# A change to a kernel

A Trainium2 kernel in raw Bass. Each change is traced through the code before it is run; then its result is given, and at the end why.

## The inputs

From the reference program:

~~~python
kernel_name = 'mk_decoder_postln_d1_seqx_r4_5ae26f'
~~~

The reference program's inputs, by name, type and shape:

~~~text
x: float32 [16, 112, 256]
ctx_768: float32 [16, 375, 192]
L0_attn_Wq: float32 [256, 256]
L0_attn_Wk: float32 [256, 64]
L0_attn_Wv: float32 [256, 64]
L0_attn_Wo: float32 [256, 256]
L0_xattn_Wq: float32 [256, 1024]
L0_xattn_Wk: float32 [192, 1024]
L0_xattn_Wv: float32 [192, 1024]
L0_xattn_Wout: float32 [1024, 256]
L0_xattn_bout: float32 [256]
L0_ffn_W1: float32 [1024, 256]
L0_ffn_b1: float32 [1024]
L0_ffn_W2: float32 [256, 1024]
L0_ffn_b2: float32 [256]
~~~

## The kernel

This version passes the check below. Parts that the changes do not touch are left out, as marked.

~~~python
from contextlib import ExitStack
import concourse.bass as bass
from concourse import mybir
F32 = mybir.dt.float32
F16 = mybir.dt.float16
ALU = mybir.AluOpType
ACT = mybir.ActivationFunctionType
AX = mybir.AxisListType
P = 128
NB, T, D = 16, 112, 256
NT = NB * T
NH_S, NG, DH_S = 16, 4, 16
NJ = NH_S // NG
DPAD = 32
SC, CD = 375, 192
NKEY = NB * SC
NH, DH = 8, 128
# ... lines 18 to 20 left out
WSCALE = 32.0
KT = 125
NKT = NKEY // KT
GT = 4
NGRP = NKT // GT
QB = 256
NQB = NT // QB
QT = QB // P
KC = 500
NKC = NKEY // KC
QC = 448
NQC = NT // QC
VW = 2 * DH + 1
KPAD = 16
SIM_SCALE = 1.5 * DH ** -0.5
LIFT = 5.545177444479562 / SIM_SCALE
WA_Q, WA_K, WA_V = 0, NJ * P, NJ * P + P
WA_N = WA_V + NG * DH_S
CH = 1000
def build(nc, xT, x, WA, Wo, ctxT, Wq, Wk, Wv, Wout, bout, W1T, b1, W2T, b2, o_dram, out):
    with ExitStack() as top:
        def sb(stack, name, shape, dt):
            return stack.enter_context(nc.sbuf_tensor(name, shape, dt))
        def sem(name):
            return top.enter_context(nc.semaphore(name))
        def credit(eng, s, n):
            eng.sem_inc(s, n)
        psum = top.enter_context(nc.psum_tensor("psum", [P, 8, 512], F32))
# ... lines 49 to 59 left out
        def counted(eng, start, end, step):
            return eng.Fori(start, end - step + 1, step)
# ... lines 62 to 68 left out
        def layer_norm(tag, to_dram=False):
# ... lines 70 to 72 left out
            with nc.Block() as block:
                @block.vector
                def _(v):
# ... lines 76 to 83 left out
                    def low(b, r):
                        v.wait_ge(s_hi, b + r + 1)
                        v.tensor_tensor(yT_lo[:, :, bass.ds((b + r) * T, T)],
                                        psum[:, r, 0:2 * T].rearrange("p (k t) -> p k t", k=2),
                                        yT_hi[:, :, bass.ds((b + r) * T, T)],
                                        ALU.subtract).then_inc(s_lo, 1)
                    def normalise(b):
                        for r in range(2):
# ... lines 92 to 96 left out
                            v.tensor_scalar(norm_buf[r][:, :], res[:, b + r, :], meanvar[:, b + r, 0:1],
                                            rstd[:, bass.ds(b + r, 1)], ALU.subtract, ALU.mult).then_inc(s_n, 1)
# ... lines 99 to 110 left out
                def _(a):
                    a.wait_ge(s_agg, NB + 1)
                    a.activation(rstd[:, :], rstd[:, :], ACT.Sqrt).then_inc(s_sq, 1)
                    if not to_dram:
                        with counted(a, 0, NB, 2) as b:
                            for r in range(2):
                                a.wait_ge(s_t, b + r + 3)
                                a.activation(yT_hi[:, :, bass.ds((b + r) * T, T)],
                                             psum[:, r, 0:2 * T].rearrange("p (k t) -> p k t", k=2),
                                             ACT.Copy).then_inc(s_hi, 1)
# ... lines 121 to 130 left out
                def _(pe):
# ... lines 132 to 134 left out
                    with counted(pe, 0, NB, 2) as b:
                        for r in range(2):
                            pe.wait_ge(s_n, b + r + 1)
                            pe.wait_ge(s_lo, b + r + 1)
# ... lines 139 to 141 left out
                            mm.then_inc(s_t, 1)
                @block.sync
                def _(sp):
# ... lines 145 to 148 left out
                    with counted(sp, 0, NB, 2) as b:
                        for r in range(2):
                            sp.wait_ge(s_n, b + r + 1)
                            sp.dma_start(out[bass.ds((b + r) * T, T), :], norm_buf[r][:, :]).then_inc(
# ... lines 153 to 155 left out
        with ExitStack() as ab:
# ... lines 157 to 161 left out
            wkv = {n: [sb(ab, f"w{n}_{part}", [P, INNER], F16) for part in ("hi", "lo", "s_hi", "s_lo")]
                   for n in "kv"}
            with ExitStack() as pa:
# ... lines 165 to 173 left out
                q_hi = sb(pa, "q_hi", [P, NJ, NT], F16)
# ... lines 175 to 183 left out
                s_x, s_wa, s_wo, s_res = sem("a_x"), sem("a_wa"), sem("a_wo"), sem("a_res")
                s_stage = [sem(f"a_stage{r}") for r in range(2)]
                s_staged = sem("a_staged")
                s_const, s_g, s_prep, s_split = sem("a_const"), sem("a_g"), sem("a_prep"), sem("a_split")
                s_pj, s_ph, s_pl = sem("a_pj"), sem("a_ph"), sem("a_pl")
                (s_s, s_mx, s_sub, s_exp, s_T, s_ptc, s_av, s_rd, s_nrm, s_at, s_atc, s_wop, s_add, s_bn) = [
                    sem("a_" + n) for n in ("s", "mx", "sub", "exp", "T", "ptc", "av", "rd", "nrm", "at",
# ... lines 191 to 199 left out
                with nc.Block() as block:
# ... lines 201 to 212 left out
                    def _(g):
# ... lines 214 to 223 left out
                        for i, task in enumerate(tasks):
# ... lines 225 to 241 left out
                            elif i == 3:
                                hi, lo = [w[:, :, :].rearrange("p h n -> p (h n)") for w in (wout_hi, wout_lo)]
                                run(g.tensor_copy(hi, flat))
                                run(g.tensor_tensor(lo, flat, hi, ALU.subtract))
                            else:
                                c0 = (i - 4) * CH
                                hi, lo, s = [t[:, c0:c0 + CH] for t in (ctx_hi, ctx_lo, ctx_s)]
# ... lines 249 to 255 left out
                    def _(pe):
                        pe.wait_ge(s_split, 4)
                        with pe.Fori(0, NQC) as c:
                            cols = bass.ds(c * QC, QC)
                            for j in range(NJ + 1):
                                pe.wait_ge(s_pl, c * 9 + (j + 1 if j < NJ else 8))
                                w = slice(WA_Q + j * P, WA_Q + (j + 1) * P)
                                for n, (k, wt, xt) in enumerate([(k, wt, xt) for k in range(2) for wt, xt in (
                                        (wa_hi, yT_hi), (wa_hi, yT_lo), (wa_lo, yT_hi))]):
                                    mm = pe.matmul(psum[:, j, 0:QC], lhsT=wt[:, k, w], rhs=xt[:, k, cols],
                                                   start=(n == 0), stop=(n == 5))
                                mm.then_inc(s_pj, 1)
                            pe.wait_ge(s_pl, c * 9 + 9)
                            for i in range(QC // T):
                                for n, (k, wt, xt) in enumerate([(k, wt, xt) for k in range(2) for wt, xt in (
                                        (wa_hi, yT_hi), (wa_hi, yT_lo), (wa_lo, yT_hi))]):
                                    mm = pe.matmul(psum[0:T, 5, i * 64:(i + 1) * 64],
                                                   lhsT=xt[:, k, bass.ds(c * QC + i * T, T)],
                                                   rhs=wt[:, k, WA_V:WA_N], start=(n == 0), stop=(n == 5))
                            mm.then_inc(s_pj, 1)
# ... lines 276 to 278 left out
                        def scores(b, r):
                            u = b * 2 + r
                            pe.wait_ge(s_sub, u + 1)
                            tok = bass.ds(b * T, T)
                            for jj in range(2):
                                j = 2 * r + jj
                                for n, (q, k) in enumerate(((q_hi, kb_hi), (q_hi, kb_lo), (q_lo, kb_hi))):
                                    mm = pe.matmul(psum[0:T, j, 0:NG * T].rearrange("p (g t) -> p g t", g=NG),
                                                   lhsT=q[:, j, tok], rhs=k[:, :, tok],
                                                   start=(n == 0), stop=(n == 2))
                            mm.then_inc(s_s, 1)
                        def transposes(b, r):
# ... lines 291 to 293 left out
                            for hh in range(8):
                                mm = pe.transpose(psum[0:T, 4 + hh // 4, (hh % 4) * T:(hh % 4 + 1) * T],
                                                  prob[r][:, hh, :], ident[0:T, 0:T])
                            mm.then_inc(s_T, 1)
                        def weighted_v(b, r):
# ... lines 299 to 301 left out
                            for hh in range(8):
                                mm = pe.matmul(psum[0:T, 6, hh * (DH_S + 1):(hh + 1) * (DH_S + 1)],
                                               lhsT=probT[r][:, hh, :], rhs=vs[:, b, hh % NG, :],
                                               start=True, stop=True)
                            mm.then_inc(s_av, 1)
                        def att_transposes(b):
                            pe.wait_ge(s_nrm, b * 2 + 3)
                            pe.wait_ge(s_add, b + 1)
                            for k in range(2):
                                mm = pe.transpose(psum[:, 7, k * T:(k + 1) * T], att[:, k * P:(k + 1) * P],
                                                  ident[0:T, 0:T])
                            mm.then_inc(s_at, 1)
                        def project(b):
                            pe.wait_ge(s_atc, b + 1)
                            for k in range(2):
                                mm = pe.matmul(psum[0:T, 7, D:2 * D], lhsT=attT[:, k, :], rhs=wo32[:, k, :],
                                               start=(k == 0), stop=(k == 1))
                            mm.then_inc(s_wop, 1)
# ... lines 320 to 341 left out
                    def _(a):
                        with a.Fori(0, NQC) as c:
                            cols = bass.ds(c * QC, QC)
                            for j in range(NJ):
                                a.wait_ge(s_pj, c * 6 + j + 1)
                                a.activation(q_hi[:, j, cols], psum[:, j, 0:QC], ACT.Copy,
                                             scale=1 / WSCALE).then_inc(s_ph, 1)
                            a.wait_ge(s_pj, c * 6 + NJ + 1)
                            a.wait_ge(s_prep, 2)
                            for g in range(NG):
                                rows32 = slice(g * DPAD, (g + 1) * DPAD)
                                a.activation(kb_hi[rows32, g, cols], psum[rows32, NJ, 0:QC], ACT.Copy,
                                             scale=1 / WSCALE).then_inc(s_ph, 1)
                        def exps(b, r):
                            u = b * 2 + r
                            a.wait_ge(s_sub, u + 3)
                            a.wait_ge(s_T, u + 1)
                            a.activation(prob[r][:, :, :], shifted[r][:, :, :], ACT.Exp,
                                         scale=DH_S ** -0.5).then_inc(s_exp, 1)
                        def copy_probT(b, r):
                            u = b * 2 + r
                            a.wait_ge(s_T, u + 3)
                            a.wait_ge(s_av, u + 1)
# ... lines 365 to 387 left out
                    def _(v):
# ... lines 389 to 402 left out
                        with v.Fori(0, NQC) as c:
                            cols = bass.ds(c * QC, QC)
                            for j in range(NJ):
                                v.wait_ge(s_ph, c * 8 + j + 1)
                                v.scalar_tensor_tensor(q_lo[:, j, cols], psum[:, j, 0:QC], 1 / WSCALE,
                                                       q_hi[:, j, cols], ALU.mult, ALU.subtract).then_inc(s_pl, 1)
                            for g in range(NG):
                                rows32 = slice(g * DPAD, (g + 1) * DPAD)
# ... lines 411 to 415 left out
                            v.tensor_scalar(vs[:, bass.ds(c * 4, 4), :, 0:DH_S],
                                            psum[0:T, 5, 0:256].rearrange("p (b g d) -> p b g d", b=4, g=NG),
                                            1 / WSCALE, None, ALU.mult).then_inc(s_pl, 1)
                        def shift(b, r):
                            u = b * 2 + r
                            sc = psum[0:T, 2 * r:2 * r + 2, 0:4 * T].rearrange("p c (h t) -> p c h t", h=4)
                            v.wait_ge(s_s, u + 1)
                            v.wait_ge(s_exp, u + 1)
                            v.tensor_reduce(mx[r][:, :].rearrange("p (c h) -> p c h", c=2), sc, AX.X,
                                            ALU.max).then_inc(s_mx, 1)
                            v.wait_ge(s_mx, u + 1)
                            for c in range(2):
                                ins = v.tensor_tensor(
                                    shifted[r][:, 4 * c:4 * c + 4, :],
                                    psum[0:T, 2 * r + c, 0:4 * T].rearrange("p (h t) -> p h t", h=4),
                                    mx[r][:, 4 * c:4 * c + 4].unsqueeze(2).broadcast_to([T, 4, T]), ALU.subtract)
                            ins.then_inc(s_sub, 1)
                        def normalise(b, r):
                            u = b * 2 + r
                            av = psum[0:T, 6, 0:8 * (DH_S + 1)].rearrange("p (h w) -> p h w", h=8)
                            v.wait_ge(s_av, u + 3)
                            v.reciprocal(rden[:, :], av[:, :, DH_S]).then_inc(s_rd, 1)
# ... lines 438 to 440 left out
                            for jj in range(2):
                                ins = v.tensor_tensor(
                                    heads[:, 2 * r + jj, :, :], av[:, 4 * jj:4 * jj + 4, 0:DH_S],
                                    rden[:, 4 * jj:4 * jj + 4].unsqueeze(2).broadcast_to([T, 4, DH_S]), ALU.mult)
                            ins.then_inc(s_nrm, 1)
# ... lines 446 to 451 left out
                        def batch(b, first=False, last=False):
                            shift(b, 1)
# ... lines 454 to 456 left out
                            if not last:
                                shift(b + 1, 0)
                            normalise(b, 1)
                        credit(v, s_sub, 2)
                        credit(v, s_nrm, 1)
                        credit(v, s_add, 1)
                        v.wait_ge(s_res, 16)
                        shift(0, 0)
                        batch(0, first=True)
                        with v.Fori(1, NB - 1) as b:
                            batch(b)
                        batch(NB - 1, last=True)
                        residual(NB - 1)
            layer_norm("ln1_")
            with ExitStack() as pb:
                k_hi = sb(pb, "k_hi", [P, 2, NKEY + KPAD], F16)
                k_lo = sb(pb, "k_lo", [P, 2, NKEY + KPAD], F16)
                v_all = sb(pb, "v_all", [P, NKT, VW], F16)
                q_hi = sb(pb, "qx_hi", [P, 2, QB], F16)
                q_lo = sb(pb, "qx_lo", [P, 2, QB], F16)
                shifted = [sb(pb, f"sx{r}", [P, GT, QB], F32) for r in range(2)]
                e32 = [sb(pb, f"e32_{r}", [P, GT, QB], F32) for r in range(2)]
                e_hi = [sb(pb, f"e_hi{r}", [P, GT, QB], F16) for r in range(2)]
                e_lo = [sb(pb, f"e_lo{r}", [P, GT, QB], F16) for r in range(2)]
                part_max = sb(pb, "part_max", [P, QT, NKC], F32)
                row_max = sb(pb, "row_max", [P, QT], F32)
# ... lines 483 to 499 stand in the diff
                    def __init__(self, banks=(0, 0), parts=0):
                        self.banks, self.parts = list(banks), parts
                        self.more, self.more_parts = [0, 0], 0
                    def bank(self, i):
                        self.more[i] += 1
                        return self.banks[i] + self.more[i]
                    def part(self):
                        self.more_parts += 1
                        return self.parts + self.more_parts
                    def counts(self):
                        return self.banks, self.parts, list(self.more), self.more_parts
                    def rewind(self, counts):
                        self.banks, self.parts, self.more, self.more_parts = counts
                    def skip(self, banks, parts):
                        self.banks = [self.banks[i] + banks[i] for i in range(2)]
                        self.parts = self.parts + parts
                def block_turns(h, qb, kind):
                    mid, parts = (MID, MID_PARTS) if kind in ("k", "v") else (MID7, 1)
# ... lines 518 to 578 stand in the diff
                with nc.Block() as block:
                    @block.tensor
                    def _(pe):
                        def scores(f, step, hp, np_, r):
                            pe.wait_ge(s_sub, f + 1)
                            for i in range(GT):
                                keys = bass.ds((step * GT + i) * KT, P)
                                for n, (k, q) in enumerate(((k_hi, q_hi), (k_hi, q_lo), (k_lo, q_hi))):
                                    mm = pe.matmul(psum[:, 2 * r + i // 2, (i % 2) * QB:(i % 2 + 1) * QB],
                                                   lhsT=k[:, hp, keys], rhs=q[:, np_, :],
                                                   start=(n == 0), stop=(n == 2))
                            mm.then_inc(s_qk, 1)
                        def attend(f, step, r, first=False, last=False):
                            pe.wait_ge(s_lo, f + 3)
                            for i in range(GT):
                                for t in range(QT):
                                    start, stop = first and i == 0, last and i == GT - 1
                                    hi, lo = (e_hi, VW), (e_lo, DH + 1)
                                    for n, (e, w) in enumerate((lo, hi) if stop else (hi, lo)):
                                        mm = pe.matmul(psum[:, 4 + t, 0:w], lhsT=e[r][0:KT, i, t * P:(t + 1) * P],
                                                       rhs=v_all[0:KT, step * GT + i, 0:w],
                                                       start=start and n == 0, stop=stop and n == 1)
                            mm.then_inc(s_av, 1)
                        def side(turns, task, h, n, k0, q0):
                            what, i, index = task
                            pe.wait_ge(s_free[i], turns.bank(i))
                            hd = bass.ds(h * DH, DH)
                            bank = psum[:, 6 + i, :]
                            if what == "q":
                                for x, (k, w, y) in enumerate([(k, w, y) for k in range(2) for w, y in (
                                        (wq_hi, yT_hi), (wq_hi, yT_lo), (wq_lo, yT_hi))]):
                                    mm = pe.matmul(bank[:, 0:QB], lhsT=w[:, k, hd], rhs=y[:, k, bass.ds(q0, QB)],
                                                   start=(x == 0), stop=(x == 5))
                            elif what == "k":
                                whi, wlo, wshi, wslo = wkv["k"]
                                for x, (w, y) in enumerate(((whi, ctx_hi), (whi, ctx_lo), (wlo, ctx_hi),
                                                            (wshi, ctx_s), (wslo, ctx_s))):
                                    mm = pe.matmul(bank[:, 0:KC], lhsT=w[:, hd],
                                                   rhs=y[:, bass.ds((k0 + index) * KC, KC)],
                                                   start=(x == 0), stop=(x == 4))
                            elif what == "v":
                                whi, wlo, wshi, wslo = wkv["v"]
                                for g in range(GT):
                                    keys = bass.ds((index * GT + g) * KT, P)
                                    for x, (y, w) in enumerate(((ctx_hi, whi), (ctx_hi, wlo), (ctx_lo, whi),
                                                                (ctx_s, wshi), (ctx_s, wslo))):
# ... lines 625 to 632 stand in the diff
                                               start=True, stop=True)
                            mm.then_inc(s_full[i], 1)
                        def block_steps(h, qb, kind):
# ... lines 636 to 645 stand in the diff
                                    if kind:
                                        scores(f0 + s + 2, s + 2 - NGRP, h1 & 1, (n + 1) & 1, r)
                                else:
                                    scores(f0 + s + 2, s + 2, h & 1, n & 1, r)
                                sides(between)
                                first = isinstance(s, int) and s == 0
                                if first:
                                    pe.wait_ge(s_oev, n + 1)
                                attend(f0 + s, s, r, first, isinstance(s, int) and s == NGRP - 1)
                                sides(after)
                            walk(pe, turns, kind, step)
                        credit(pe, s_av, 2)
                        pe.wait_ge(s_init, 4)
                        start_tasks(pe, side)
                        for i in range(2):
                            pe.wait_ge(s_free[i], START[i] + (1 if i else 0))
                        scores(0, 0, 0, 0, 0)
                        scores(1, 1, 0, 0, 1)
# ... lines 664 to 684 stand in the diff
                        exps(1, 1)
                        with a.Fori(0, NH * NQB - 1) as n:
                            block_steps(n, NGRP + 2)
# ... lines 688 to 697 stand in the diff
                                    max_b[0:KT, :].unsqueeze(1).broadcast_to([KT, 2, QB]), ALU.subtract)
                            ins.then_inc(s_sub, 1)
                        def split(turns, dst_hi, dst_lo, src):
                            v.tensor_scalar(dst_hi, src, 1 / WSCALE, None, ALU.mult).then_inc(s_part, 1)
                            v.wait_ge(s_part, turns.part())
                            return v.scalar_tensor_tensor(dst_lo, src, 1 / WSCALE, dst_hi, ALU.mult, ALU.subtract)
                        def side(turns, task, h, n, k0, q0):
                            what, i, index = task
                            number = turns.bank(i)
                            bank = psum[:, 6 + i, :]
                            if what in "qkv":
                                v.wait_ge(s_full[i], number)
                            if what == "q":
                                ins = split(turns, q_hi[:, n & 1, :], q_lo[:, n & 1, :], bank[:, 0:QB])
                            elif what == "k":
                                cols = bass.ds((k0 + index) * KC, KC)
                                ins = split(turns, k_hi[:, h & 1, cols], k_lo[:, h & 1, cols], bank[:, 0:KC])
                            elif what == "v":
                                tiles4 = bass.ds(index * GT, GT)
                                ins = split(turns, v_all[0:KT, tiles4, 0:DH], v_all[0:KT, tiles4, DH + 1:VW],
# ... lines 718 to 725 stand in the diff
                                v.tensor_reduce(row_max[:, :], part_max[:, :, :], AX.X, ALU.max).then_inc(s_rm, 1)
                                v.wait_ge(s_rm, n + 1)
                                v.tensor_tensor(diag[:, :].rearrange("p (t q) -> p t q", t=QT),
                                                ident[:, :].unsqueeze(1).broadcast_to([P, QT, P]),
                                                row_max[:, :].unsqueeze(2).broadcast_to([P, QT, P]),
                                                ALU.mult).then_inc(s_dg, 1)
                                v.wait_ge(s_full[i], number)
                                ins = v.tensor_scalar(max_b[:, :], bank[:, 0:QB], -LIFT, None, ALU.add)
                            ins.then_inc(s_free[i], 1)
                            if what == "b":
                                v.wait_ge(s_free[i], number + 1)
                        def block_steps(h, qb, kind):
                            n = h * NQB + qb
                            f0 = n * NGRP
                            turns = block_turns(h, qb, kind)
# ... lines 741 to 754 stand in the diff
                        for i in range(2):
                            credit(v, s_free[i], 1)
                        for t in (k_hi, k_lo):
                            v.memset(t[:, :, NKEY:NKEY + KPAD], 0.0).then_inc(s_init, 1)
                        v.memset(v_all[:, :, DH:DH + 1], 1.0).then_inc(s_init, 1)
                        v.memset(part_max[:, :, :], 0.0).then_inc(s_init, 1)
                        v.wait_ge(s_init, 4)
                        start_tasks(v, side)
                        shift(0, 0)
                        shift(1, 1)
                        heads(v, block_steps)
                    @block.gpsimd
                    def _(g):
                        credit(g, s_lo, 2)
                        with counted(g, 0, NH * HG, 2) as f:
                            for r in range(2):
                                g.wait_ge(s_hi, f + (r + 3))
                                g.tensor_tensor(e_lo[r][0:KT, :, :], e32[r][0:KT, :, :], e_hi[r][0:KT, :, :],
                                                ALU.subtract).then_inc(s_lo, 1)
                    @block.sync
                    def _(sp):
                        credit(sp, s_od, 16)
                        with sp.Fori(0, NH) as h:
                            with sp.Fori(0, NQB) as qb:
                                sp.wait_ge(s_oev, h * NQB + qb + 2)
                                sp.dma_start(o_dram[bass.ds(qb * QB, QB), bass.ds(h * VW, VW)].rearrange(
                                    "(t p) w -> p t w", p=P), o_buf[:, :, :]).then_inc(s_od, 16)
                        sp.wait_ge(s_od, NH * NQB * 16 + 16)
        with ExitStack() as cd:
# ... lines 784 to 788 left out
            with ExitStack() as pc:
                w32 = [sb(pc, f"w32_{i}", [P, 2 * FF], F32) for i in range(2)]
                below = [sb(pc, f"below{i}", [P, 2 * FF], F32) for i in range(2)]
                scale, above_of, below_of = [sb(pc, n, [P, 2], F32) for n in ("scale", "above_of", "below_of")]
                sum_p = sb(pc, "sum_p", [P, 2], F32)
                raw = [sb(pc, f"raw{r}", [T, NH, VW], F32) for r in range(2)]
                o_sum = [sb(pc, f"o_sum{r}", [T, NH, DH], F32) for r in range(2)]
                rden = [sb(pc, f"rden_c{r}", [T, NH], F32) for r in range(2)]
                oT_hi = [sb(pc, f"oT_hi{r}", [P, NH, T], F16) for r in range(2)]
                oT_lo = [sb(pc, f"oT_lo{r}", [P, NH, T], F16) for r in range(2)]
                s_w, s_bias, s_b1, s_b2 = sem("c_w"), sem("c_bias"), sem("c_b1"), sem("c_b2")
                s_raw = [sem(f"c_raw{r}") for r in range(2)]
                (s_below, s_ab, s_tot, s_t, s_seed, s_rd, s_sum, s_on, s_tr, s_hi, s_lo, s_wp, s_add, s_bn) = [
                    sem("c_" + n) for n in ("below", "ab", "tot", "t", "seed", "rd", "sum", "on", "tr", "hi", "lo",
                                            "wp", "add", "bn")]
                with nc.Block() as block:
                    @block.sync
                    def _(sp):
                        def load_raw(b):
                            for r in range(2):
                                sp.wait_ge(s_on, b + (r + 1))
                                sp.dma_start(raw[r][:, :, :].rearrange("p h w -> p (h w)"),
                                             o_dram[bass.ds((b + r) * T, T), :]).then_inc(s_raw[r], 16)
# ... lines 812 to 819 left out
                        with counted(sp, 2, NB, 2) as b:
# ... lines 821 to 842 left out
                    def _(v):
# ... lines 844 to 848 left out
                        def thresholds():
# ... lines 850 to 853 left out
                            v.tensor_scalar(above_of[:, :], scale[:, :], 0.5, None, ALU.mult).then_inc(s_t, 1)
                            v.tensor_scalar(below_of[:, :], scale[:, :], -0.5, None, ALU.mult).then_inc(s_t, 1)
# ... lines 856 to 869 left out
                        def low(b, r):
                            v.wait_ge(s_hi, b + (r + 1))
                            v.tensor_tensor(oT_lo[r][:, :, :].rearrange("p (c h) t -> p c (h t)", c=2),
                                            psum[:, 2 * r:2 * r + 2, 0:4 * T],
                                            oT_hi[r][:, :, :].rearrange("p (c h) t -> p c (h t)", c=2),
                                            ALU.subtract).then_inc(s_lo, 1)
# ... lines 876 to 902 left out
                    def _(a):
                        with counted(a, 0, NB, 2) as b:
                            for r in range(2):
                                a.wait_ge(s_tr, b + (r + 3))
                                a.wait_ge(s_wp, b + (r + 1))
                                a.activation(oT_hi[r][:, :, :].rearrange("p (c h) t -> p c (h t)", c=2),
                                             psum[:, 2 * r:2 * r + 2, 0:4 * T], ACT.Copy).then_inc(s_hi, 1)
                    @block.tensor
                    def _(pe):
                        def transposes(b):
                            for r in range(2):
                                pe.wait_ge(s_on, b + (r + 3))
                                pe.wait_ge(s_lo, b + (r + 1))
                                for h in range(NH):
                                    mm = pe.transpose(psum[:, 2 * r + h // 4, (h % 4) * T:(h % 4 + 1) * T],
                                                      o_sum[r][:, h, :], ident[0:T, 0:T])
                                mm.then_inc(s_tr, 1)
                        def project(b):
                            for r in range(2):
                                pe.wait_ge(s_lo, b + (r + 3))
                                pe.wait_ge(s_add, b + (r + 1))
                                for n, (h, o, w) in enumerate([(h, o, w) for h in range(NH) for o, w in (
                                        (oT_hi, wout_hi), (oT_hi, wout_lo), (oT_lo, wout_hi))]):
                                    mm = pe.matmul(psum[0:T, 4 + r, 0:D], lhsT=o[r][:, h, :], rhs=w[:, h, :],
                                                   start=(n == 0), stop=(n == 3 * NH - 1))
                                mm.then_inc(s_wp, 1)
# ... lines 929 to 939 left out
            with ExitStack() as pd:
# ... lines 941 to 943 left out
                (s_f1, s_ge, s_hh, s_hl, s_f2, s_seed, s_add, s_bn) = [
                    sem("d_" + n) for n in ("f1", "ge", "hh", "hl", "f2", "seed", "add", "bn")]
                NF, NI = FF // P, QC // T
                with nc.Block() as block:
                    @block.tensor
                    def _(pe):
                        credit(pe, s_f2, NI)
                        with pe.Fori(0, NQC) as c:
                            cols = bass.ds(c * QC, QC)
                            for f in range(NF):
                                pe.wait_ge(s_ge, c * NF + f + 1)
                                for n, (k, y) in enumerate([(k, y) for k in range(2) for y in (yT_hi, yT_lo)]):
                                    mm = pe.matmul(psum[:, f % 4, 0:QC], lhsT=w1t[:, k, f * P:(f + 1) * P],
                                                   rhs=y[:, k, cols], start=(n == 0), stop=(n == 3))
                                mm.then_inc(s_f1, 1)
                            pe.wait_ge(s_hl, c * NF + NF + 2)
                            for i in range(NI):
                                pe.wait_ge(s_add, c * NI + i + 1)
                                for n, (f, y) in enumerate([(f, y) for f in range(NF) for y in (hT_hi, hT_lo)]):
                                    mm = pe.matmul(psum[0:T, 4 + i, 0:D], lhsT=y[:, f, i * T:(i + 1) * T],
                                                   rhs=w2t[:, f, :], start=(n == 0), stop=(n == 2 * NF - 1))
                                mm.then_inc(s_f2, 1)
# ... lines 966 to 1026 left out
~~~

## The check

Each version is built for the chip and then run in the instruction-level simulator with its race detector on. The run must end, and the outputs must be finite and agree with the reference within bounds. A version can fail by a data race, a semaphore race, a deadlock, NaN or inf, wrong values, a read of memory that it has not written, or a refusal by the build. The simulator fills memory that was never written with NaN and refuses most reads of bytes that still belong to an earlier tile.

## Change 1, to the kernel above

~~~diff
--- before.py
+++ after.py
@@ -483,17 +483,17 @@
                 diag = sb(pb, "diag", [P, QB], F32)
                 max_b = sb(pb, "max_b", [P, QB], F32)
                 o_buf = sb(pb, "o_buf", [P, QT, VW], F32)
-                (s_init, s_part, s_qk, s_sub, s_e, s_hi, s_lo, s_av, s_oev, s_od, s_rm, s_dg) = [
-                    sem("b_" + n) for n in ("init", "part", "qk", "sub", "e", "hi", "lo", "av", "oev",
+                (s_init, s_part, s_qk, s_sub, s_hi, s_lo, s_av, s_oev, s_od, s_rm, s_dg) = [
+                    sem("b_" + n) for n in ("init", "part", "qk", "sub", "hi", "lo", "av", "oev",
                                             "od", "rm", "dg")]
                 s_full = [sem(f"b_full{i}") for i in range(2)]
                 s_free = [sem(f"b_free{i}") for i in range(2)]
                 HG = NQB * NGRP
                 LAST_QB = NQB - 1
-                START, START_PARTS = (26, 24), 1 + NKC + NGRP
-                MID, MID_PARTS = (15, 13), 3
-                ENDING, ENDING_PARTS = (20, 18), 1 + NGRP
-                MID7 = (14, 12)
+                START, START_PARTS = (27, 24), 2 + NKC + NGRP
+                MID, MID_PARTS = (16, 12), 3
+                ENDING, ENDING_PARTS = (17, 21), 1 + NGRP
+                MID7 = (16, 10)
                 HEAD = [LAST_QB * MID[i] + ENDING[i] for i in range(2)]
                 HEAD_PARTS = LAST_QB * MID_PARTS + ENDING_PARTS
                 class Turns:
@@ -518,61 +518,59 @@
                     return Turns([START[i] + h * HEAD[i] + qb * mid[i] for i in range(2)],
                                  START_PARTS + h * HEAD_PARTS + qb * parts)
                 def walk(eng, turns, kind, step):
-                    def m(bank, piece):
-                        return [("m", bank, piece)]
+                    def pieces(s):
+                        if not kind:
+                            return [], []
+                        early = isinstance(s, int)
+                        banks = (0, 1) if (early and s == 0) or (kind == "v" and not (early and s == 1)) else (1, 0)
+                        if early:
+                            three = [("m", bank, (x % 2, x // 2)) for x, bank in enumerate(banks + (0,), 3 * s)]
+                            return three[:2], three[2:]
+                        return [("m", bank, (t, s + 2)) for t, bank in enumerate(banks)], []
                     def v(bank, tile_group):
                         return [("v", bank, tile_group)] if kind == "v" else []
-                    q, spread = [("q", 0, 0)], [("b", 0, 0)]
-                    if kind == "v":
-                        early = [(q, [], v(1, 0)), (m(0, 0), m(1, 0), v(0, 1)),
-                                 (m(1, 1), m(0, 1), v(1, 2)), (m(0, 2), m(1, 2), v(0, 3))]
-                    elif kind == "k":
-                        early = [(q, [("k", 1, 0)], []), ([("k", 0, 1)], m(1, 0), m(0, 0)),
-                                 (m(1, 1), m(0, 1), []), (m(1, 2), m(0, 2), [])]
-                    else:
-                        early = [(q, [], []), ([], m(0, 0), m(1, 0)),
-                                 (m(0, 1), m(1, 1), []), (m(0, 2), m(1, 2), [])]
+                    def k(chunk):
+                        return [("k", 1, chunk)] if kind == "k" else []
                     for s in range(4):
-                        step(s, s % 2, *(early[s] if kind else ([], [], [])))
+                        before, between = pieces(s)
+                        step(s, s % 2, before, between + (v(1, s - 1) if s else []), [])
                     trips = 3
-                    per = [0, 0] if not kind else [4, 4] if kind == "v" else [3, 3]
-                    per_parts = 2 if kind == "v" else 0
+                    per = [0, 0] if not kind else [4, 8] if kind == "v" else [4, 4]
+                    per_parts = 4 if kind == "v" else 0
                     with eng.Fori(0, trips) as j:
-                        saved = turns.counts()
+                        before_loop = turns.counts()
                         turns.skip([j * n for n in per], j * per_parts)
-                        s, p = j * 2 + 4, j * 3 + 3
-                        if kind == "v":
-                            step(s, 0, m(1, p), m(0, p), m(1, p + 1) + v(0, s))
-                            step(s + 1, 1, m(1, p + 2), m(0, p + 1), v(1, s + 1) + m(0, p + 2))
-                        elif kind:
-                            step(s, 0, m(1, p), m(0, p), m(1, p + 1))
-                            step(s + 1, 1, m(0, p + 1), m(1, p + 2), m(0, p + 2))
-                        else:
-                            step(s, 0, [], [], [])
-                            step(s + 1, 1, [], [], [])
-                        turns.rewind(saved)
+                        for r in range(2):
+                            s = j * 2 + (4 + r)
+                            before, between = pieces(s)
+                            step(s, r, before, between + v(1, s - 1), [])
+                        turns.rewind(before_loop)
                     turns.skip([trips * n for n in per], trips * per_parts)
-                    step(10, 0, [], spread if kind else [], v(1, 10))
-                    step(11, 1, [], [], v(0, 11))
+                    step(10, 0, [], ([("b", 0, 0)] if kind else []) + k(0) + v(1, 9), [])
+                    step(11, 1, [("q", 0, 0)] if kind in ("k", "v", "m") else [], k(1) + v(1, 10), v(0, 11))
                 def heads(eng, block_steps):
                     with eng.Fori(0, NH - 1) as h:
                         with eng.Fori(0, LAST_QB) as qb:
                             block_steps(h, qb, "k")
                         block_steps(h, LAST_QB, "v")
-                    with eng.Fori(0, LAST_QB) as qb:
+                    with eng.Fori(0, LAST_QB - 1) as qb:
                         block_steps(NH - 1, qb, "m")
+                    block_steps(NH - 1, LAST_QB - 1, "l")
                     block_steps(NH - 1, LAST_QB, "")
+                def after_next(h, qb):
+                    return h + (qb + 2) // NQB, (qb + 2) % NQB * QB
                 def start_tasks(eng, side):
                     t = Turns()
-                    side(t, ("q", 0, 0), 0, 0, 0, 0)
+                    for n in range(2):
+                        side(t, ("q", 0, 0), 0, n, 0, n * QB)
                     with counted(eng, 0, NKC, 2) as c:
-                        loop = Turns([1 + c // 2, c // 2], 1 + c)
+                        loop = Turns([2 + c // 2, c // 2], 2 + c)
                         for r in range(2):
                             side(loop, ("k", 1 - r, r), 0, 0, c, 0)
                     with counted(eng, 0, NGRP, 2) as c:
-                        loop = Turns([7 + c // 2 * 3, 6 + c // 2 * 3], 1 + NKC + c)
+                        loop = Turns([8 + c // 2 * 3, 6 + c // 2 * 3], 2 + NKC + c)
                         for r in range(2):
-                            for task in (("m", 0, c + r), ("m", 1, c + r), ("v", r, c + r)):
+                            for task in (("m", 0, (0, c + r)), ("m", 1, (1, c + r)), ("v", r, c + r)):
                                 side(loop, task, 0, 0, 0, 0)
                     t = Turns([START[0] - 1, START[1]], START_PARTS)
                     side(t, ("b", 0, 0), 0, 0, 0, 0)
@@ -625,8 +623,9 @@
                                         mm = pe.matmul(bank[:, g * DH:(g + 1) * DH], lhsT=y[:, keys],
                                                        rhs=w[:, hd], start=(x == 0), stop=(x == 4))
                             elif what == "m":
-                                mm = pe.matmul(bank[:, 0:KC], lhsT=q_hi[:, n & 1, i * P:(i + 1) * P],
-                                               rhs=k_hi[:, h & 1, bass.ds(index * KC, KC)], start=True, stop=True)
+                                t, piece = index
+                                mm = pe.matmul(bank[:, 0:KC], lhsT=q_hi[:, n & 1, t * P:(t + 1) * P],
+                                               rhs=k_hi[:, h & 1, bass.ds(piece * KC, KC)], start=True, stop=True)
                             else:
                                 pe.wait_ge(s_dg, n + 1)
                                 mm = pe.matmul(bank[:, 0:QB], lhsT=ones[:, :], rhs=diag[:, :],
@@ -636,10 +635,14 @@
                             n = h * NQB + qb
                             f0 = n * NGRP
                             turns = block_turns(h, qb, kind)
-                            h1, q1 = (h + 1, 0) if kind == "v" else (h, qb * QB + QB)
+                            h1 = h + 1 if kind == "v" else h
                             def sides(tasks):
                                 for task in tasks:
-                                    side(turns, task, h + 1 if task[0] == "k" else h1, n + 1, qb * 2, q1)
+                                    if task[0] == "q":
+                                        h2, q2 = after_next(h, qb)
+                                        side(turns, task, h2, n + 2, 0, q2)
+                                    else:
+                                        side(turns, task, h + 1 if task[0] == "k" else h1, n + 1, qb * 2, 0)
                             def step(s, r, before, between, after):
                                 sides(before)
                                 if isinstance(s, int) and s >= NGRP - 2:
@@ -664,21 +667,30 @@
                         heads(pe, block_steps)
                     @block.scalar
                     def _(a):
-                        def exps(f, r):
+                        def exp_full(f, r):
                             a.wait_ge(s_sub, f + 3)
                             a.wait_ge(s_lo, f + 1)
                             a.activation(e32[r][0:KT, :, :], shifted[r][0:KT, :, :], ACT.Exp,
-                                         scale=SIM_SCALE).then_inc(s_e, 1)
+                                         scale=SIM_SCALE)
+                        def exp_hi(f, r):
                             a.wait_ge(s_av, f + 1)
                             a.activation(e_hi[r][0:KT, :, :], shifted[r][0:KT, :, :], ACT.Exp,
                                          scale=SIM_SCALE).then_inc(s_hi, 1)
+                        def exps(f, r):
+                            exp_full(f, r)
+                            exp_hi(f, r)
                         def block_steps(n, groups):
-                            with counted(a, 2, groups, 2) as s:
+                            with counted(a, 2, min(groups, NGRP), 2) as s:
                                 for r in range(2):
                                     exps(n * NGRP + s + r, r)
+                            if groups > NGRP:
+                                exps(n * NGRP + NGRP, 0)
+                                exp_full(n * NGRP + NGRP + 1, 1)
                             a.wait_ge(s_av, n * NGRP + NGRP + 2)
                             a.wait_ge(s_od, n * 16 + 16)
                             a.activation(o_buf[:, :, :], psum[:, 4:6, 0:VW], ACT.Copy).then_inc(s_oev, 1)
+                            if groups > NGRP:
+                                exp_hi(n * NGRP + NGRP + 1, 1)
                         credit(a, s_hi, 2)
                         credit(a, s_oev, 1)
                         exps(0, 0)
@@ -688,10 +700,12 @@
                         block_steps(NH * NQB - 1, NGRP)
                     @block.vector
                     def _(v):
-                        def shift(f, r):
+                        def shift(f, r, sides_within=lambda: None):
                             v.wait_ge(s_qk, f + 1)
                             v.wait_ge(s_hi, f + 1)
                             for c in range(2):
+                                if c == 1:
+                                    sides_within()
                                 ins = v.tensor_tensor(
                                     shifted[r][0:KT, 2 * c:2 * c + 2, :],
                                     psum[0:KT, 2 * r + c, :].rearrange("p (i q) -> p i q", i=2),
@@ -718,8 +732,8 @@
                                             psum[0:KT, 6 + i, :].rearrange("p (g d) -> p g d", g=GT))
                             elif what == "m":
                                 v.wait_ge(s_full[i], number)
-                                one = slice(index, index + 1) if isinstance(index, int) else bass.ds(index, 1)
-                                ins = v.tensor_reduce(part_max[:, i, one], bank[:, 0:KC], AX.X, ALU.max)
+                                t, piece = index
+                                ins = v.tensor_reduce(part_max[:, t, bass.ds(piece, 1)], bank[:, 0:KC], AX.X, ALU.max)
                             else:
                                 v.wait_ge(s_free[0], number)
                                 v.wait_ge(s_free[1], turns.banks[1] + turns.more[1] + 1)
@@ -741,14 +755,14 @@
                             h1 = h + 1 if kind == "v" else h
                             def sides(tasks):
                                 for task in tasks:
-                                    side(turns, task, h + 1 if task[0] == "k" else h1, n + 1, qb * 2, 0)
+                                    side(turns, task, h + 1 if task[0] == "k" else h1,
+                                         n + 2 if task[0] == "q" else n + 1, qb * 2, 0)
                             def step(s, r, before, between, after):
                                 sides(before)
-                                spread = [t for t in between if t[0] == "b"]
-                                sides(spread)
+                                sides([t for t in between if t[0] == "b"])
                                 if kind or not (isinstance(s, int) and s >= NGRP - 2):
-                                    shift(f0 + s + 2, r)
-                                sides([t for t in between if t[0] != "b"])
+                                    shift(f0 + s + 2, r, lambda: sides([t for t in between if t[0] == "m"]))
+                                sides([t for t in between if t[0] in "kv"])
                                 sides(after)
                             walk(v, turns, kind, step)
                         credit(v, s_sub, 2)
~~~

### Trace

1. Hunks in order.
- Semaphores: `s_e` is dropped. START, MID, ENDING and MID7 become (27,24), (16,12), (17,21), (16,10), and START_PARTS becomes 2+NKC+NGRP.
- `walk`: new `pieces(s)` places the max pieces on banks 6 and 7 with index (t, piece). `per` becomes [4,8] / [4,4] and `per_parts` becomes 4. The q task moves to step 11, k to steps 10 and 11, v to one per step.
- `heads`, `after_next`, `start_tasks`: a kind "l" block is added, q is fetched two blocks ahead, and two q tasks run at the start.
- PE `side` and `sides`: the m index becomes a tuple; q uses n + 2 and q2.
- Scalar: `exps` is split, and the last `exp_hi` moves behind the `o_buf` copy.
- Vector: `shift` gets `sides_within`; m writes `part_max[:, t, piece]`; sides take n + 2 for q.

2. Start counts. Sizes: NKC=12, NGRP=12, NQB=7.
- Bank index 0 takes 2 q, 6 k, then 6 trips of 3 tasks (m, m, v at r=0; m and m at r=1 split over both banks). Each trip puts m0, v0, m0 on bank 0 and m1, m1, v1 on bank 1.
- Bank 0 reaches 2+6+18=26, and b makes 27. Bank 1 reaches 6+18=24.
- The loop bases `[2 + c // 2, c // 2]` and `[8 + c // 2 * 3, 6 + c // 2 * 3]` agree, and parts 2+12+12=26 agree.

3. Is the second start q safe on bank 0? PE waits for `s_free[0]` >= 2. That is the credit of 1 plus vector's `.then_inc(s_free[i], 1)` after the first split, so the bank has been read. It writes `q_hi[:, 1, :]`, which block 0's m tasks (n+1=1) read. The first m of block 0 on PE waits for a later `s_free[0]` value, 28, so those bytes are written first.

4. Start b: vector waits for `s_free[0]` >= 27 (1+26) and `s_free[1]` >= 24+0+1=25 (1+24). Both are met. It writes diag, s_dg becomes 1, and PE's `s_dg, n + 1` = 1 passes. After b, s_free = (28, 25) and s_full = (27, 24).

5. Coverage of pieces.
- Steps 0 to 3 take x = 3s..3s+2, so x = 0..11, which is chunks 0..5 for t = 0, 1.
- Steps 4 to 9 take chunk s+2 = 6..11 for both t.
- All 24 entries of `part_max` are written.

6. Totals for kind "k".
- Early steps: three tasks each. Banks (0,1)+(0) at s=0 and (1,0)+(0) after give bank 0 two and bank 1 one per step, so 8 and 4.
- Steps 4 to 9 give one on each bank per step, so 6 and 6.
- b and q on bank 0, and two k on bank 1, give 16 and 12, equal to MID. Without k, (16,10) equals MID7.
- Kind "v": 14+1+1+1=17 on bank 0, 10+11=21 on bank 1, equal to ENDING. Parts 12+1=13 also match.
The block constants therefore assume 6 m per bank over the dynamic loop.

7. The inner loop. `with eng.Fori(0, trips) as j:` has trips=3, and `for r in range(2)` makes two steps per trip, s = 4..9. Each step for "k" issues `[("m", bank, (t, s + 2)) for t, bank in enumerate(banks)]`, one task per bank. One trip thus uses each bank 2 times. `per` says [4, 4]. For "v" a trip uses 2 on bank 0 and 2+2=4 on bank 1 with 2 parts, where the code says [4, 8] and 4. Does anything else consume the difference? `between` from `pieces` is [] here, and `after` is []. Nothing does.

8. First block, h=0, qb=0, kind "k", bases (27, 24).
- After the early steps: uses are bank 0 8 and bank 1 4; s_free = (36, 29), s_full = (35, 28).
- Trip j=0, s=4: banks (1,0). PE's bank 1 number is 24+4+1=29, met by 29. The bank 0 number is 27+8+1=36, met by 36. s=5 uses 30 and 37, also met.
- At the end of trip 0: s_free = (38, 31), s_full = (37, 30).
- Trip j=1, s=6: `turns.skip([j * n for n in per], ...)` adds 4. The first task is on bank 1, number 24+4+4+1=33. PE stops at `pe.wait_ge(s_free[i], turns.bank(i))` with 33 against 31 at most.
- Vector at the same task computes 33 and waits `v.wait_ge(s_full[i], number)` with s_full[1]=30.

9. Who could raise s_free[1] to 33? After the opening credit, only vector's `ins.then_inc(s_free[i], 1)` in `side` does, and vector is stopped on s_full[1]. That is raised only by PE's `mm.then_inc(s_full[i], 1)`, which lies behind the stopped wait. Scalar and gpsimd touch neither. The two queues wait on each other for ever, on every schedule. The middle and last trips are never reached.

10. Could another failure come sooner?
- `shift` with `sides_within`: PE issues the scores before the `between` m, whose bank 0 predecessor is in `before`, which vector evacuates before the shift. At s=0 the bank 0 uses are 28 and 29; for the second PE waits 29, raised after the first reduce. No cycle and no overlap.
- `part_max` is rewritten at step 0 only after the start b's `v.wait_ge(s_rm, n + 1)`.

11. Dropping `s_e`: gpsimd waits `s_hi`, incremented by `exp_hi`, which is issued behind `exp_full` on the same engine. The Trainium skill gives ScalarE a strict FIFO queue, which alone is not a completion claim. The printed old gpsimd code waited only `s_hi` too, so the e32 ordering there is unaltered. The delayed `exp_hi` lies at a block end, after the hang.

12. Build items: `after_next` uses `% NQB` on a loop value; the printed lines do not show whether such an expression is accepted. `bass.ds(piece, 1)` with a Python int has a static form. Operands stay legal: the reduce reads one PSUM tensor and writes SBUF fp32.

13. Ranking: the mismatch of step 7 is certain and is met in the first block, second trip. No race appears in the printed lines before it. The remaining doubt is the build's handling of `%`. The forecast is a hang, with the tensor and vector queues waiting on b_free1 and b_full1.

Verdict before the run: it deadlocks (chance of passing: 3 in 100).

### Result

The version deadlocked.

~~~text
DeadlockException: Deadlock detected!
simulate(): machine quiescent with 6 timeline(s) still parked — deadlock:
  Core 0: DVE waits for PE, PE waits for DVE.
  The program has branches, so an instruction said to be still to come may never run.
  Core 0: DVE is stuck at I-7770 (FusedRegOps, just before kernel.py:736): b_full1 (Sem150) is 30 and must be >= 33. PE I-1612 (Matmult, kernel.py:627) adds 1 on each pass of its loop, and PE is stuck in that loop at I-7582; 32 more instructions would add to it.
  Core 0: PE is stuck at I-7582 (FusedRegOps, just before kernel.py:627): b_free1 (Sem152) is 31 and must be >= 33. DVE I-5357 (TensorReduce, kernel.py:736) adds 1 on each pass of its loop, and DVE is stuck in that loop at I-7770; 32 more instructions would add to it.
  Core 0: ACT is stuck at I-5087 (RegisterAlu, just before kernel.py:673): b_sub (Sem141) is 10 and must be >= 11. DVE I-5373 (TensorTensor, kernel.py:709) adds 1 on each pass of its loop, and DVE is stuck in that loop at I-7770; 37 more instructions would add to it.
  Core 0: SP is stuck at I-7819 (FusedRegOps, just before kernel.py:794): b_oev (Sem145) is 1 and must be >= 2. ACT I-5127 (Activation, kernel.py:691) would add 1, but comes 17 instructions after I-5087, where ACT is stuck; 1 more instruction would add to it.
  Core 0: PL is stuck at I-6285 (TensorTensor, kernel.py:786): b_hi (Sem142) is 10 and must be >= 11. ACT I-5091 (Activation, kernel.py:677) adds 1 on each pass of its loop, and ACT is stuck in that loop at I-5087; 5 more instructions would add to it.
~~~

## Trying a fix

Steps 7 to 9 found this: in the second trip `per` gives b_free1 and b_full1 the target 33, while b_free1 is 31 and b_full1 30. A trip uses (2, 2), or (2, 4) with two parts for "v"; the same slip stands in `per_parts`.

~~~diff
--- before.py
+++ after.py
@@ -536,6 +536,6 @@
                         step(s, s % 2, before, between + (v(1, s - 1) if s else []), [])
                     trips = 3
-                    per = [0, 0] if not kind else [4, 8] if kind == "v" else [4, 4]
-                    per_parts = 4 if kind == "v" else 0
+                    per = [0, 0] if not kind else [2, 4] if kind == "v" else [2, 2]
+                    per_parts = 2 if kind == "v" else 0
                     with eng.Fori(0, trips) as j:
                         before_loop = turns.counts()
~~~

With early uses (8, 4), three trips of (2, 2) and the last two steps, a "k" block ends at (16, 12), equal to MID; "v" ends at (17, 21) with 13 parts, equal to ENDING. Kind "l" lacks its q, but nothing on these banks follows it. The remaining risk is a hidden fault in the delayed `exp_hi` or the early q; the recounted waits s_hi, s_av and s_sub order both, so passing is likely. Chance of passing: 90 in 100.

The patched version passed the check.

The run agrees with these counts, though it cannot test the end totals of kind "l", which no later wait uses; it was in the simulator, not on a chip. The patch cures the fault, adds no wait and gives up no part of the change. No run tested `per_parts` alone. The forecast's "the recounted waits s_hi, s_av and s_sub order both" holds for the delayed `exp_hi`; the early q is ordered by `s_full`, `s_free` and `s_part`.

## Why change 1 failed

The deciding rule comes from the code: what `turns.skip` adds for one trip must equal the tasks that the trip issues on each bank, and the parts must equal its splits. Before the change `per` and the trip's tasks agreed: three per bank for "k", four per bank and two splits for "v". A chip would hang too, since the Trainium skill's page "Debugging Trainium Hangs" names unsatisfiable semaphore waits as a cause.

The trace in hindsight. The forecast before the first run was right, and steps 7 to 9 decided it.

Step 9 is false in "The middle and last trips are never reached": trip j = 1, the middle one, is entered and stops at its first task; only j = 2 is never reached.

Step 1 is false in "v to one per step": step 0 has none and step 11 has two, `v(1, 10)` and `v(0, 11)`. Step 6 counts them rightly as 11 and 1.

Step 2 is false in "m, m, v at r=0; m and m at r=1": each `r` issues two m tasks and a v, so a trip has six tasks, three on each bank. Its next sentence about each trip and its totals of 26 and 24 are right.

Step 12's doubt about `% NQB` is settled for the build, since the program was built and simulated. Step 11 cites no completion rule for `e32` behind `s_hi`; the patched version keeps that order and passes the simulator, which does not settle the chip.

To carry over. When tasks are redistributed in a loop whose semaphore thresholds are computed from hand-kept per-trip counts, recount each semaphore's increments per trip for every block kind. Then compare the first wait of the second trip with the value reached after the first.
